# A change to a kernel

A Trainium2 kernel in Tile. Each change is traced through the code before it is run; then its result is given, and at the end why.

## The inputs

From the reference program:

~~~python
kernel_name = 'mk_conv_seq_d4_conv_nchw192_85d34d'
~~~

The reference program's inputs, by name, type and shape:

~~~text
x: float32 [4, 192, 56, 56]
L0_conv_bn_gamma: float32 [192]
L0_conv_bn_beta: float32 [192]
L0_conv_qkv_w: float32 [576, 192]
L0_conv_qkv_b: float32 [576]
L0_conv_dm_w: float32 [49, 64, 7, 7]
L0_conv_dm_b: float32 [49]
L0_conv_rel_bias: float32 [49, 6]
L0_conv_proj_w: float32 [192, 192]
L0_conv_proj_b: float32 [192]
L0_conv_c1_w: float32 [768, 192]
L0_conv_c1_b: float32 [768]
L0_conv_c2_w: float32 [192, 768]
L0_conv_c2_b: float32 [192]
L1_conv_wg1: float32 [32, 192]
L1_conv_bn2_g: float32 [32]
L1_conv_bn2_b: float32 [32]
L1_conv_bn2_m: float32 [32]
L1_conv_bn2_v: float32 [32]
L1_conv_wg2: float32 [32, 32]
L1_conv_bg2: float32 [32]
L1_conv_beta: float32 [1]
L1_conv_w1d: float32 [192, 192, 3]
L1_conv_b1d: float32 [192]
L1_conv_bn1_g: float32 [192]
L1_conv_bn1_b: float32 [192]
L1_conv_bn1_m: float32 [192]
L1_conv_bn1_v: float32 [192]
L2_conv_n1g: float32 [192]
L2_conv_n1b: float32 [192]
L2_conv_qkv_w: float32 [576, 192]
L2_conv_qkv_b: float32 [576]
L2_conv_temp: float32 [6, 1, 1]
L2_conv_rpb: float32 [225, 6]
L2_conv_proj_w: float32 [192, 192]
L2_conv_proj_b: float32 [192]
L2_conv_hft_w: float32 [192, 1, 3, 3]
L2_conv_hft_b: float32 [192]
L2_conv_n2g: float32 [192]
L2_conv_n2b: float32 [192]
L2_conv_fc1_w: float32 [768, 192]
L2_conv_fc1_b: float32 [768]
L2_conv_sgn_g: float32 [384]
L2_conv_sgn_b: float32 [384]
L2_conv_sg_w: float32 [384, 1, 3, 3]
L2_conv_sg_b: float32 [384]
L2_conv_fc2_w: float32 [192, 384]
L2_conv_fc2_b: float32 [192]
L3_conv_ln_w: float32 [192]
L3_conv_ln_b: float32 [192]
L3_conv_in_proj_w: float32 [384, 192]
L3_conv_conv_w: float32 [192, 1, 3, 3]
L3_conv_conv_b: float32 [192]
L3_conv_x_proj_w: float32 [4, 20, 192]
L3_conv_dt_proj_w: float32 [4, 192, 12]
L3_conv_dt_proj_b: float32 [4, 192]
L3_conv_A_log: float32 [4, 192, 4]
L3_conv_Ds: float32 [4, 192]
L3_conv_out_norm_w: float32 [192]
L3_conv_out_norm_b: float32 [192]
L3_conv_out_proj_w: float32 [192, 192]
~~~

## The kernel

This version passes the check below. Parts that the changes do not touch are left out, as marked.

~~~python
from contextlib import ExitStack
import numpy as np
import concourse.bacc as bacc
import concourse.bass as bass
import concourse.tile as tile
from concourse import mybir
from concourse.bass_utils import run_bass_kernel_spmd
from concourse.masks import make_identity
F32 = mybir.dt.float32
AF = mybir.ActivationFunctionType
ALU = mybir.AluOpType
AX = mybir.AxisListType
PSUM = bass.MemoryType.PSUM
DRAM = bass.MemoryType.DRAM
B, C, H, W = 4, 192, 56, 56
HW = H * W
HALF = 96
CH = 448
NCHUNK = HW // CH
EPS = 1e-5
HEADS, HD, WIN = 6, 32, 7
# ... lines 22 to 26 left out
WS, STRIDE, PADW = 8, 6, 62
NS, DTR, SCH = 4, 12, 784
NSC = HW // SCH
class Pack:
    def __init__(self, p):
        self.p, self.parts, self.at, self.n = p, [], {}, 0
# ... lines 33 to 37 left out
        self.at[name] = (self.n, a.shape)
# ... lines 39 to 64 left out
def pack_layer01(i):
# ... lines 66 to 88 left out
    conv = np.zeros((2, 64, 4, WIN, 2, K49), np.float32)
# ... lines 90 to 114 left out
def pack_layer2(i):
# ... lines 116 to 132 left out
    bias = g("rpb")[idx]
    p128.add("bias", np.tile(bias.transpose(0, 2, 1), (2, 1, 1)))
# ... lines 135 to 147 left out
    for at in (0, 32):
# ... lines 149 to 161 left out
    tiles = {}
# ... lines 163 to 168 left out
def pixels(ap):
    return ap.rearrange("(h p) n -> p h n", p=HALF)
def bcast(ap, axis, n):
    a = ap.unsqueeze(axis)
    shape = list(a.shape)
    shape[axis] = n
    return a.to_broadcast(shape)
def rows2(ap, w=W):
    return ap.rearrange("p (y x) -> p y x", x=w)
class Norm:
    def __init__(self, nc, pool, parts, groups):
# ... lines 180 to 182 left out
        self.eps = pool.tile([parts, 1], F32, name=f"eps_{parts}_{groups}")
        nc.vector.memset(self.eps, EPS)
    def __call__(self, work, psum, tag, src, out):
# ... lines 186 to 189 left out
        mean = psum.tile([P, CH], F32, name="ln_mean", tag=tag)
# ... lines 191 to 195 left out
        sq = work.tile([P, G, CH], F32, name="ln_sq", tag="ln_sq")
        nc.scalar.activation(sq, xc, AF.Square)
        var = psum.tile([P, CH], F32, name="ln_var", tag=tag)
        for k in range(G):
            nc.tensor.matmul(var, self.ones, sq[:, k], start=(k == 0), stop=(k == G - 1))
        rstd = work.tile([P, CH], F32, name="ln_rstd", tag="ln_rstd")
        nc.scalar.activation(rstd, var, AF.Sqrt, bias=self.eps)
        nc.vector.reciprocal(rstd, rstd)
        for k in range(G):
            nc.vector.tensor_mul(out[:, k], like(xc[:, k]), like(rstd))
def dwconv3(nc, dst, pad, w, b):
    for t in range(9):
        src = pad[:, t // 3 : t // 3 + H, t % 3 : t % 3 + W]
        if t == 0:
            nc.vector.tensor_scalar(dst, src, w[:, 0:1], b, ALU.mult, ALU.add)
        else:
            nc.vector.scalar_tensor_tensor(dst, src, w[:, t : t + 1], dst, ALU.mult, ALU.add)
def zero_border(nc, pad):
    n = H + 2
    nc.gpsimd.memset(pad[:, 0:1, :], 0.0)
    nc.gpsimd.memset(pad[:, n - 1 : n, :], 0.0)
    nc.gpsimd.memset(pad[:, 1 : n - 1, 0:1], 0.0)
    nc.gpsimd.memset(pad[:, 1 : n - 1, n - 1 : n], 0.0)
def layers01(tc, x_in, packs, aps, dst):
    nc = tc.nc
    with ExitStack() as ctx:
        const = ctx.enter_context(tc.tile_pool(name="a_const", bufs=1))
        dram = ctx.enter_context(tc.tile_pool(name="a_dram", bufs=1, space=DRAM))
# ... lines 224 to 228 left out
        with tc.tile_pool(name="a_stat", bufs=2) as sp:
            stats = sp.tile([HALF, 2, B * NCHUNK, nc.vector.BN_STATS_DIM], F32, name="stats", bufs=1)
            for b in range(B):
                xs = sp.tile([HALF, 2, HW], F32, name="xs")
                nc.sync.dma_start(xs, pixels(x_in[b]))
                for h in range(2):
                    for c in range(NCHUNK):
                        nc.vector.bn_stats(stats[:, h, b * NCHUNK + c, :], xs[:, h, c * CH : (c + 1) * CH])
# ... lines 237 to 255 left out
        with tc.tile_pool(name="a_ps0", bufs=1, space=PSUM) as ps0, tc.tile_pool(name="a_sb0", bufs=1) as sb0:
# ... lines 257 to 270 left out
            nc.vector.tensor_copy(bnr, bcast(bn_c, 2, 112))
# ... lines 272 to 298 left out
        with tc.tile_pool(name="a_zero", bufs=1) as zp:
# ... lines 300 to 304 left out
        xp = ctx.enter_context(tc.tile_pool(name="a_x", bufs=2))
        p1 = ctx.enter_context(tc.tile_pool(name="a_1", bufs=1))
        p2 = ctx.enter_context(tc.tile_pool(name="a_2", bufs=2))
        ps_conv = ctx.enter_context(tc.tile_pool(name="a_psc", bufs=2, space=PSUM))
        ps_t = ctx.enter_context(tc.tile_pool(name="a_pst", bufs=2, space=PSUM))
        ps_mm = ctx.enter_context(tc.tile_pool(name="a_psm", bufs=2, space=PSUM))
        ps_acc = ctx.enter_context(tc.tile_pool(name="a_psa", bufs=2, space=PSUM))
# ... lines 312 to 314 left out
        def begin(b):
            x = xp.tile([HALF, 2, HW], F32, name="x")
            nc.sync.dma_start(x, pixels(x_in[b]))
            xr = x.rearrange("p h (a y x) -> p h a y x", a=2, x=W)
            for c in range(7):
                xpc = p2.tile([HALF, 2, 4, 2, W], F32, name="xpc", tag="xpc")
                for h in range(2):
                    nc.scalar.copy(xpc[:, h].rearrange("p i a x -> p a i x"), xr[:, h, :, 4 * c : 4 * c + 4, :])
                vt = p2.tile([112, NG, 4, 64], F32, name="vt", tag="vt")
                for j in range(2):
                    pv = ps_mm.tile([112, 2, C], F32, name="pv", tag="mm")
                    for i in range(2):
                        for h in range(2):
                            nc.tensor.matmul(
                                pv[:, i],
                                xpc[:, h, 2 * j + i].rearrange("p a x -> p (a x)"),
                                w["a96.wv"][:, h],
                                start=(h == 0),
                                stop=(h == 1),
                            )
                    nc.vector.tensor_add(
                        vt[:, :, 2 * j : 2 * j + 2, :].rearrange("p g i c -> p i g c"),
                        pv.rearrange("p i (g c) -> p i g c", c=64),
                        bcast(v_bias, 1, 2).rearrange("p i (g c) -> p i g c", c=64),
                    )
                for a in range(2):
                    y0 = 3 + 28 * a + 4 * c
                    nc.sync.dma_start(
                        vmem[b % 2][:, 3 : 3 + W, y0 : y0 + 4, :].rearrange("g x y c -> x g (y c)"),
                        vt[56 * a : 56 * a + 56].rearrange("p g i c -> p g (i c)"),
                    )
            return x
        def logits(x, hd, attn, rsum, slot):
            q = qk_in[hd % 2]
            xr = x.rearrange("p h (i r x) -> p h i r x", r=2, x=W)
            for c in range(4):
                pq = ps_mm.tile([128, 7, W], F32, name="pqk", tag="mm")
# ... lines 352 to 360 left out
                for r in range(2):
                    i0 = 7 * c + 2 - r
                    s = slice(64 * r, 64 * r + 64)
                    nc.scalar.activation(
                        q[s, i0 : i0 + 7, 3 : 3 + W],
                        pq[s],
                        AF.Identity,
                        bias=qk_bias[s, hd : hd + 1],
                        scale=qk_scale[s],
                    )
            s98 = p2.tile([98, 14, 2, W], F32, name="s98", tag="s98")
            for c in range(4):
                pc = ps_conv.tile([98, 7, W], F32, name="pc")
                for m in range(4):
                    for dx in range(WIN):
                        t = m * WIN + dx
                        nc.tensor.matmul(
                            pc,
                            w["a128.conv"][:, t, :],
# ... lines 380 to 383 left out
                y0 = 7 * (c % 2)
                nc.scalar.activation(
                    s98[:, y0 : y0 + 7, c // 2, :], pc, AF.Identity, bias=rel_bias[:, hd : hd + 1]
                )
            for y0, n in ((0, 5), (5, 5), (10, 4)):
                pt = ps_t.tile([112, 5, 98], F32, name="pt")
                for i in range(n):
                    nc.tensor.transpose(
                        pt[:, i, :], s98[:, y0 + i].rearrange("p a x -> p (a x)"), ident[:98, :98]
                    )
                v = pt[:, :n, :].rearrange("p i (r k) -> p (i r) k", k=K49)
                mx = p2.tile([112, 10], F32, name="mx", tag="mx")
                nc.vector.tensor_reduce(mx[:, : 2 * n], v, AX.X, ALU.max)
                nc.vector.tensor_sub(attn[:, slot, 2 * y0 : 2 * (y0 + n), :], v, bcast(mx[:, : 2 * n], 2, K49))
            nc.scalar.activation(attn[:, slot], attn[:, slot], AF.Exp)
            nc.vector.tensor_reduce(rsum[:, slot], attn[:, slot], AX.X, ALU.add)
            nc.vector.reciprocal(rsum[:, slot], rsum[:, slot])
        def aggregate(b, g, attn, o, dxs):
            og = o[:, :, 64 * g : 64 * g + 64].rearrange("p y (h c) -> p y h c", c=HD)
            for dx in dxs:
# ... lines 404 to 409 left out
                for dy in range(WIN):
                    k = dy * WIN + dx
                    vv = v[:, dy : dy + 28, :].rearrange("p y (h c) -> p y h c", c=HD)
                    wt = bcast(attn[:, :, :, k].rearrange("p h y -> p y h"), 3, HD)
# ... lines 414 to 419 left out
        def normalize(g, rsum, o):
            og = o[:, :, 64 * g : 64 * g + 64].rearrange("p y (h c) -> p y h c", c=HD)
            nc.vector.tensor_mul(og, og, bcast(rsum.rearrange("p h y -> p y h"), 3, HD))
        def mlp(x, o):
            xr = x.rearrange("p h (a n) -> p h a n", a=2)
            for c in range(7):
                px = slice(4 * c * W, 4 * (c + 1) * W)
                ot = p2.tile([HALF, 2, 2, 4, W], F32, name="ot", tag="xpc")
                for h in range(2):
                    pt = ps_mm.tile([HALF, 4, 2, W], F32, name="pot", tag="mm")
                    for i in range(4):
                        nc.tensor.transpose(
                            pt[:, i].rearrange("p a x -> p (a x)"),
# ... lines 433 to 435 left out
                    nc.scalar.copy(ot[:, h].rearrange("p a i x -> p i a x"), pt)
                for h in range(2):
                    pp = ps_mm.tile([HALF, 2, CH // 2], F32, name="pp", tag="mm")
                    for k in range(2):
                        nc.tensor.matmul(
                            pp,
# ... lines 442 to 446 left out
                    nc.vector.scalar_tensor_tensor(
                        xr[:, h, :, px], pp, w["a96.proj_b"][:, h : h + 1], xr[:, h, :, px], ALU.add, ALU.add
                    )
                acc = [ps_acc.tile([HALF, 2, CH // 2], F32, name="pacc", tag="acc") for _ in range(2)]
                for m in range(6):
                    ph = ps_mm.tile([128, 2, CH // 2], F32, name="ph", tag="mm")
                    for k in range(2):
                        nc.tensor.matmul(
                            ph,
                            w["a96.c1T"][:, k, 128 * m : 128 * m + 128],
                            xr[:, k, :, px],
# ... lines 458 to 460 left out
                    hm = p2.tile([128, 2, CH // 2], F32, name="hm", tag="hm")
                    nc.scalar.activation(hm, ph, AF.Gelu, bias=w["a128.c1_b"][:, m : m + 1])
# ... lines 463 to 470 left out
                for h in range(2):
                    nc.vector.scalar_tensor_tensor(
                        xr[:, h, :, px], acc[h], w["a96.c2_b"][:, h : h + 1], xr[:, h, :, px], ALU.add, ALU.add
                    )
        def filters(x):
            gs = p1.tile([32, NCHUNK], F32, name="gs")
            for c in range(NCHUNK):
                pg = ps_mm.tile([32, CH], F32, name="pg", tag="mm")
                for h in range(2):
                    nc.tensor.matmul(
                        pg, w["a96.wg1T"][:, h], x[:, h, c * CH : (c + 1) * CH], start=(h == 0), stop=(h == 1)
                    )
                junk = p2.tile([32, CH], F32, name="junk", tag="hm")
                nc.scalar.activation(junk, pg, AF.Relu, bias=t2, scale=s2, accum_out=gs[:, c : c + 1])
# ... lines 485 to 487 left out
            px = ps_mm.tile([32, 1], F32, name="pxg", tag="mm")
            nc.tensor.matmul(px, w["a32.wg2T"], xg, start=True, stop=True)
            xt = p1.tile([32, 1], F32, name="xt")
            nc.scalar.activation(xt, px, AF.Tanh, bias=w["a32.bg2"])
# ... lines 492 to 494 left out
            psum_s = ps_mm.tile([32, 1], F32, name="pxs", tag="mm")
# ... lines 496 to 503 left out
            plo = ps_mm.tile([HALF, 32], F32, name="plo", tag="mm")
# ... lines 505 to 507 left out
            phi = ps_mm.tile([HALF, 32], F32, name="phi", tag="mm")
# ... lines 509 to 511 left out
            for h in range(2):
# ... lines 513 to 518 left out
                mm = p1.tile([HALF, 1], F32, name="m_max", tag="m_max")
                nc.vector.tensor_reduce(mm, mr, AX.X, ALU.max)
                nc.vector.scalar_tensor_tensor(m, mr, mm, m, ALU.is_equal, ALU.mult)
                pt = ps_mm.tile([32, HALF], F32, name="p_oh", tag="mm")
                nc.tensor.transpose(pt, m, ident[:HALF, :HALF])
                mt = p1.tile([32, HALF], F32, name="m_t", tag="m_t")
                nc.vector.tensor_copy(mt, pt)
                pf = ps_mm.tile([HALF, DCT * DCT], F32, name="p_f", tag="mm")
                nc.tensor.matmul(pf, mt, w["a32.basis"], start=True, stop=True)
                nc.vector.tensor_copy(filt[:, h], pf)
        def gate(b, x):
            yv = p1.tile([HALF, 2], F32, name="yv")
            for h in range(2):
                r1 = p1.tile([HALF, H * DCT], F32, name="pool_x")
                nc.vector.tensor_reduce(r1, x[:, h].rearrange("p (n i) -> p n i", i=H // DCT), AX.X, ALU.add)
                r2 = p1.tile([HALF, DCT * DCT], F32, name="pool_y")
                nc.vector.tensor_reduce(
                    r2.rearrange("p (a b) -> p a b", b=DCT),
                    r1.rearrange("p (a i b) -> p a b i", i=H // DCT, b=DCT),
# ... lines 538 to 544 left out
            py = ps_mm.tile([HALF, 2], F32, name="py", tag="mm")
# ... lines 546 to 557 left out
            for h in range(2):
                nc.scalar.activation(x[:, h], x[:, h], AF.Copy, scale=sc[:, h : h + 1])
            nc.sync.dma_start(pixels(dst[b]), x)
        units = [(b, g) for b in range(B) for g in range(NG)]
        xs, tiles = {}, {}
        def prepare(u, slot):
            b, g = units[u]
            if slot == 0:
                if g == 0:
                    xs[b] = begin(b)
# ... lines 568 to 575 left out
        for u, (b, g) in enumerate(units):
            if g == 0:
                o = p1.tile([112, 28, C], F32, name="o", tag="o")
            attn, rsum = tiles.pop(u)
# ... lines 580 to 586 left out
            if g == NG - 1:
                x = xs.pop(b)
# ... lines 589 to 592 left out
def strided(ap, step, n):
    return bass.AP(ap.tensor, ap.offset, [list(ap.ap[0]), [step, n]] + [list(d) for d in ap.ap[1:]])
def layer2(tc, src, packs, aps, dst):
    nc = tc.nc
    with ExitStack() as ctx:
        const = ctx.enter_context(tc.tile_pool(name="b_const", bufs=1))
# ... lines 599 to 605 left out
        with tc.tile_pool(name="b_ps0", bufs=1, space=PSUM) as ps0:
# ... lines 607 to 631 left out
        pp = ctx.enter_context(tc.tile_pool(name="b_p", bufs=1))
        for b in range(B):
            p = pp.tile([HALF, 2, HW], F32, name="p", tag="p")
            with ExitStack() as stage:
                l2_attention(nc, tc, stage, w, ident, ones, norm, src[b], p)
            with ExitStack() as stage:
                l2_mlp(nc, tc, stage, w, norm, norm_z, src[b], p, dst[b])
def l2_attention(nc, tc, stage, w, ident, ones, norm, src, p):
    p1 = stage.enter_context(tc.tile_pool(name="b_a1", bufs=1))
    p2 = stage.enter_context(tc.tile_pool(name="b_a2", bufs=2))
    ps = stage.enter_context(tc.tile_pool(name="b_aps", bufs=3, space=PSUM))
    ps1 = stage.enter_context(tc.tile_pool(name="b_aps1", bufs=1, space=PSUM))
    xn = p1.tile([97, 2, PADW, PADW], F32, name="xn")
    for k in range(2):
        nc.gpsimd.memset(xn[:, k], 0.0)
    nc.gpsimd.memset(xn[HALF:97, 0, 3 : 3 + H, 3 : 3 + W], 1.0)
# ... lines 648 to 650 left out
    for c in range(NCHUNK):
        xl = p2.tile([HALF, 2, 8, W], F32, name="xl", tag="xl")
        nc.sync.dma_start(xl.rearrange("p h y x -> p h (y x)"), pixels(src)[:, :, c * CH : (c + 1) * CH])
        norm(p2, ps, "mm", xl, xn[:HALF, :, 3 + 8 * c : 11 + 8 * c, 3 : 3 + W])
    def project(quads):
        nq = len(quads)
        xw = p2.tile([97, 2, 2, 4, 64], F32, name="xw", tag="xw")
        at = 0
        while at < nq:
            wy, t = divmod(quads[at], 5)
            n = min(nq - at, 5 - t)
            for k in range(2):
                for g in range(2):
                    y, x = STRIDE * (wy + 5 * g), STRIDE * 2 * t
                    nc.gpsimd.tensor_copy(
                        xw[:, k, g, 2 * at : 2 * (at + n)].rearrange("p w (y x) -> p w y x", x=WS),
                        strided(xn[:, k, y : y + WS, x : x + WS], STRIDE, 2 * n),
                    )
            at += n
        q, kk = (p2.tile([HALF, 2, 2, 4, 64], F32, name=n, tag=n) for n in ("q", "k"))
        for h in range(2):
            for wn, t in (("wq", q), ("wk", kk)):
                pq = ps.tile([HALF, 2, 4, 64], F32, name="pq", tag="mm")
# ... lines 674 to 682 left out
                if wn == "wq":
                    nc.scalar.activation(
                        t[:, h, :, : 2 * nq], pq[:, :, : 2 * nq], AF.Copy, scale=w["b96.temp"][:, h : h + 1]
                    )
                else:
                    nc.scalar.copy(t[:, h, :, : 2 * nq], pq[:, :, : 2 * nq])
        v = p2.tile([128, 2, 2, C], F32, name="v", tag="v")
        for i in range(nq):
            pv = ps.tile([128, 2, C], F32, name="pv", tag="mm")
# ... lines 692 to 703 left out
    def softmax(nq, q, kk, h):
        s = ps1.tile([128, 3, 512], F32, name="s", tag="s")
        for hd in range(3):
            c = slice(32 * hd, 32 * hd + 32)
# ... lines 708 to 718 left out
        nc.vector.tensor_add(
            ev,
            s[:, :, : 128 * nq].rearrange("p h (i j) -> p h i j", j=64),
            bcast(w["b128.bias"][:, 3 * h : 3 * h + 3], 2, 2 * nq),
# ... lines 723 to 725 left out
        nc.vector.tensor_sub(ev, ev, bcast(mx[:, :, : 2 * nq], 3, 64))
        nc.scalar.activation(ev, ev, AF.Exp)
        return e
    def values(quads, v, e, h):
        nq = len(quads)
        et = p2.tile([128, 2, 3, 128], F32, name="et", tag="et")
        for i in range(nq):
            pt = ps.tile([128, 3, 128], F32, name="pt", tag="mm")
            for hd in range(3):
                nc.tensor.transpose(
                    pt[:, hd], e[:, hd, 2 * i : 2 * i + 2].rearrange("p w j -> p (w j)"), ident
                )
            nc.scalar.copy(et[:, i], pt)
        for wx in range(2):
            r = slice(64 * wx, 64 * wx + 64)
            os = ps1.tile([HALF, 2, 2, 2, 64], F32, name=f"os{wx}", tag=f"os{wx}")
            for hd in range(3):
                c = slice(32 * hd, 32 * hd + 32)
# ... lines 744 to 761 left out
    before = None
    for q0 in range(0, 25, 2):
        quads = list(range(q0, min(q0 + 2, 25)))
        q, kk, v = project(quads)
        for h in range(2):
            e = softmax(len(quads), q, kk, h)
            if before is not None:
# ... lines 769 to 771 left out
    for h in range(2):
        o, s = (acc[:, h, j, 3 : 3 + H, 3 : 3 + W] for j in range(2))
        nc.vector.reciprocal(s, s)
        nc.vector.tensor_mul(o, o, s)
    for c in range(NCHUNK):
        for h in range(2):
            po = ps.tile([HALF, 8, W], F32, name="po", tag="mm")
            for k in range(2):
                nc.tensor.matmul(
                    po,
# ... lines 782 to 786 left out
            nc.scalar.activation(
                rows2(p[:, h, c * CH : (c + 1) * CH]), po, AF.Identity, bias=w["b96.proj_b"][:, h : h + 1]
            )
def l2_mlp(nc, tc, stage, w, norm, norm_z, src, p, dst):
    p1 = stage.enter_context(tc.tile_pool(name="b_m1", bufs=1))
    p2 = stage.enter_context(tc.tile_pool(name="b_m2", bufs=2))
    ps = stage.enter_context(tc.tile_pool(name="b_mps", bufs=6, space=PSUM))
    F = W + 2
    def chunk(c):
        return slice(c * CH, (c + 1) * CH)
# ... lines 797 to 806 left out
    def add_up(t, u, n):
        m = n // 2
        uv = bcast(u.rearrange("p (y x) -> p y x", x=m), 3, 2)
        for r in range(2):
            v = t.rearrange("p (y r x s) -> p y r x s", r=2, x=m, s=2)[:, :, r]
            nc.vector.tensor_add(v, v, uv)
# ... lines 813 to 819 left out
    pad = p1.tile([HALF, 2, F, F], F32, name="pad", tag="pad")
    sv = s2.rearrange("p (h y x) -> p h y x", h=2, x=W // 2)
    for h in range(2):
        zero_border(nc, pad[:, h])
        pv = p[:, h].rearrange("p (y r x s) -> p y r x s", r=2, x=W // 2, s=2)
        for r in range(2):
            nc.vector.tensor_sub(
                pad[:, h, 1 + r : 1 + H : 2, 1 : 1 + W].rearrange("p y (x s) -> p y x s", s=2),
                pv[:, :, r],
                bcast(sv[:, h], 3, 2),
            )
    gate = p1.tile([HALF, 2, HW], F32, name="gate", tag="big")
    for h in range(2):
        dwconv3(nc, rows2(gate[:, h]), pad[:, h], w["b96.hft_w"][:, h], w["b96.hft_b"][:, h : h + 1])
        nc.scalar.activation(gate[:, h], gate[:, h], AF.Sigmoid)
        nc.vector.tensor_mul(p[:, h], p[:, h], gate[:, h])
    xn = p1.tile([HALF, 2, HW], F32, name="xn2", tag="pad")
    for c in range(NCHUNK):
        xl = p2.tile([HALF, 2, CH], F32, name="xl2", tag="xl2")
        nc.sync.dma_start(xl, pixels(src)[:, :, chunk(c)])
        nc.gpsimd.tensor_add(p[:, :, chunk(c)], p[:, :, chunk(c)], xl)
        norm(p2, ps, "mm", p[:, :, chunk(c)], xn[:, :, chunk(c)])
    def fc1(m, c):
        pz = ps.tile([128, CH], F32, name="pz", tag="mm")
        for k in range(2):
            nc.tensor.matmul(
                pz,
                w["b96.fc1T"][:, k, 128 * m : 128 * m + 128],
                xn[:, k, chunk(c)],
# ... lines 849 to 851 left out
        return pz
# ... lines 853 to 855 left out
    for c in range(NCHUNK):
        for m in range(3):
            nc.scalar.activation(
                z2[:, m, 1 + 8 * c : 9 + 8 * c, 1 : 1 + W],
                rows2(fc1(3 + m, c)),
                AF.Gelu,
                bias=w["b128.fc1_b"][:, 3 + m : 4 + m],
            )
    for c in range(NCHUNK):
        zc = z2[:, :, 1 + 8 * c : 9 + 8 * c, 1 : 1 + W]
        norm_z(p2, ps, "mm", zc, zc)
        for m in range(3):
            nc.scalar.activation(
                zc[:, m],
                zc[:, m],
                AF.Identity,
                bias=w["b128.sgn_b"][:, m : m + 1],
                scale=w["b128.sgn_g"][:, m : m + 1],
            )
    g = p1.tile([128, 3, HW], F32, name="g", tag="big")
    for m in range(3):
        dwconv3(nc, rows2(g[:, m]), z2[:, m], w["b128.sg_w"][:, m], w["b128.sg_b"][:, m : m + 1])
    for c in range(NCHUNK):
        z1 = p2.tile([128, 3, CH], F32, name="z1", tag="ln_xc")
        for m in range(3):
            nc.scalar.activation(z1[:, m], fc1(m, c), AF.Gelu, bias=w["b128.fc1_b"][:, m : m + 1])
        nc.gpsimd.tensor_mul(z1, z1, g[:, :, chunk(c)])
        out = p2.tile([HALF, 2, CH], F32, name="out2", tag="xl2")
        for h in range(2):
            po = ps.tile([HALF, CH], F32, name="po2", tag="mm")
            for m in range(3):
                nc.tensor.matmul(
                    po, w["b128.fc2T"][:, m, HALF * h : HALF * h + HALF], z1[:, m], start=(m == 0), stop=(m == 2)
                )
            nc.vector.scalar_tensor_tensor(
                out[:, h], po, w["b96.fc2_b"][:, h : h + 1], p[:, h, chunk(c)], ALU.add, ALU.add
            )
        nc.sync.dma_start(pixels(dst)[:, :, chunk(c)], out)
def layer3(tc, src, packs, aps, dst):
    nc = tc.nc
    with ExitStack() as ctx:
        const = ctx.enter_context(tc.tile_pool(name="c_const", bufs=1))
        dram = ctx.enter_context(tc.tile_pool(name="c_dram", bufs=1, space=DRAM))
        w = load_packs(nc, const, packs, aps)
        inT = w["c96.inT"]
        in_b = const.tile([HALF, 4], F32, name="in_b")
        with tc.tile_pool(name="c_ps0", bufs=1, space=PSUM) as ps0:
            pb = ps0.tile([HALF, 4], F32, name="pb")
            for m in range(4):
                for k in range(2):
                    nc.tensor.matmul(
                        pb[:, m : m + 1],
                        inT[:, k, HALF * m : HALF * m + HALF],
                        w["c96.ln_b"][:, k : k + 1],
                        start=(k == 0),
                        stop=(k == 1),
                    )
            nc.vector.tensor_copy(in_b, pb)
        for k in range(2):
            nc.vector.tensor_scalar_mul(inT[:, k], inT[:, k], w["c96.ln_w"][:, k : k + 1])
        a_neg = const.tile([128, 4, 6], F32, name="a_neg")
        nc.scalar.activation(a_neg, w["c128.A_log"], AF.Exp)
        nc.vector.tensor_scalar_mul(a_neg, a_neg, -1.0)
        d_sum = const.tile([HALF, 2], F32, name="d_sum")
        nc.vector.tensor_reduce(d_sum, w["c96.Ds"], AX.X, ALU.add)
        ones = const.tile([HALF, HALF], F32, name="c_ones")
        nc.vector.memset(ones, 1.0 / C)
        eps = const.tile([HALF, 1], F32, name="c_eps")
        nc.vector.memset(eps, EPS)
        ident = const.tile([HALF, HALF], F32, name="c_ident")
        make_identity(nc, ident)
        diag = const.tile([HALF, 2, 9, HALF], F32, name="diag")
        for h in range(2):
            for t in range(9):
# ... lines 930 to 941 stand in the diff
        last = per.tile([128, 2, 6], F32, name="last")
        prods = [[dram.tile([40, HW], F32, name=f"prod{b}_{o}") for o in range(2)] for b in range(B)]
# ... lines 944 to 1071 stand in the diff
            for s in range(2)
            for o in range(2)
            for c in (range(NSC) if s == 0 else reversed(range(NSC)))
        ]
        loaded, sized = {}, {}
        def load(t):
            b, o, s, c = steps[t]
            px = slice(c * SCH, (c + 1) * SCH)
            m = prods[b][o]
            dr = p2.tile([64, SCH], F32, name="dr", tag="dr")
            for h in range(2):
                nc.sync.dma_start(dr[32 * h : 32 * h + DTR], m[20 * s : 20 * s + DTR, px])
            bc = []
            for i in range(2):
                r = 20 * s + DTR + NS * i
                v = p2.tile([128, SCH], F32, name=f"bc{i}", tag=f"bc{i}")
                nc.sync.dma_start(v, bcast(m[r : r + NS, px], 1, 32))
                bc.append(v)
            loaded[t] = (dr, *bc)
        def sizes(t):
            b, o, s, c = steps[t]
            px = slice(c * SCH, (c + 1) * SCH)
            dr, b_, c_ = loaded.pop(t)
            dts, dus = [], []
            k = o + 2 * s
            for h in range(2):
                dts.append(p2.tile([HALF, SCH], F32, name=f"dt{h}", tag=f"dt{h}"))
                dus.append(p2.tile([HALF, SCH], F32, name=f"du{h}", tag=f"du{h}"))
            for a in range(2):
                cols = slice(a * SC2, (a + 1) * SC2)
                pds = [ps.tile([HALF, SC2], F32, name="pd", tag="mm") for h in range(2)]
                for h in range(2):
                    nc.tensor.matmul(
                        pds[h],
                        w["c128.dtw"][32 * h : 32 * h + DTR, k, HALF * h : HALF * h + HALF],
                        dr[32 * h : 32 * h + DTR, cols],
                        start=True,
                        stop=True,
                    )
                for h in range(2):
                    nc.scalar.activation(dts[h][:, cols], pds[h], AF.Softplus, bias=w["c96.dt_b"][:, h, k : k + 1])
            exp_set()
            sized[t] = (dts, dus, b_, c_)
            def mul(h):
                u = us[b % 2]
                if o == 0:
                    nc.vector.tensor_mul(dus[h], dts[h], u[:, h, px])
                else:
                    uv = u[:, h].rearrange("p (y x) -> p x y", x=W)[:, px.start // H : px.stop // H]
                    nc.vector.tensor_mul(rows2(dus[h], H), rows2(dts[h], H), uv)
            return mul
        groups = [(t, h, j) for t in range(len(steps)) for h in range(2) for j in range(3)]
        reps = {}
        def rep(tiles, key, pool, tag):
            t, h, j = key
            r = slice(32 * j, 32 * j + 32)
            pr = pool.tile([128, 1024], F32, name=tag, tag=tag)
            for lo, hi in ((0, 512), (512, SCH)):
                yield nc.tensor.matmul(
                    pr[:, lo:hi], w["c96.rep"][r], tiles[h][r, lo:hi], start=True, stop=True
                )
            reps[tag, key] = pr[:, :SCH]
        def repeat(i):
            parts = []
            if i >= 0:
                parts.append(rep(sized[groups[i][0]][1], groups[i], ps_u, "rep_u"))
            if i + AHEAD < len(groups):
                key = groups[i + AHEAD]
                parts.append(rep(sized[key[0]][0], key, ps_d, "rep_d"))
            for _ in range(3):
                for p in parts:
                    next(p, None)
            if i + AHEAD < len(groups):
                t, h, j = key
                b, o, s, c = steps[t]
                da = p2.tile([128, SCH], F32, name="da", tag="da", bufs=AHEAD + 1)
                g = 3 * h + j
                k = o + 2 * s
                nc.scalar.activation(da, reps.pop(("rep_d", key)), AF.Exp, scale=a_neg[:, k, g : g + 1])
                reps["da", key] = da
        def add_y(t, h, hs):
            b, o, s, c = steps[t]
            px = slice(c * SCH, (c + 1) * SCH)
            u = us[b % 2]
            for a in range(2):
                py = ps.tile([HALF, SC2], F32, name="py", tag="mm")
                cols = slice(a * SC2, (a + 1) * SC2)
                for j in range(3):
                    nc.tensor.matmul(
                        py[32 * j : 32 * j + 32], w["c128.sum"], hs[j][:, cols], start=True, stop=True
                    )
                pa = slice(px.start + a * SC2, px.start + (a + 1) * SC2)
                if o == 0 and s == 0:
                    nc.vector.scalar_tensor_tensor(
                        y[:, h, pa], u[:, h, pa], d_sum[:, h : h + 1], py, ALU.mult, ALU.add
                    )
                elif o == 0:
                    nc.vector.tensor_add(y[:, h, pa], y[:, h, pa], py)
                else:
                    yv = y[:, h].rearrange("p (y x) -> p x y", x=W)[:, pa.start // H : pa.stop // H]
                    nc.vector.tensor_add(yv, yv, rows2(py, H))
        def run(gen, n=None):
            while n is None or n > 0:
                if next(gen, gen) is gen:
                    return
                if n is not None:
# ... lines 1178 to 1184 stand in the diff
                mul(h)
# ... lines 1186 to 1199 stand in the diff
                    load(t + 1)
                if (h, j) == (0, 2) and t + 1 < len(steps):
                    mul = sizes(t + 1)
                dts, dus, b_, c_ = sized[t]
                repeat(i)
# ... lines 1205 to 1212 stand in the diff
                head = c == (NSC - 1 if s else 0)
                nc.vector.tensor_tensor_scan(st[:, r], da[:, r], st[:, r], 0.0 if head else l0, ALU.mult, ALU.add)
                nc.gpsimd.tensor_copy(l1, st[:, 0:1] if s else st[:, SCH - 1 : SCH])
                nc.gpsimd.tensor_mul(st, st, c_)
                hs.append(st)
                if j == 2:
                    waiting.append((i + 2, t, h, hs))
                    hs = []
                while waiting and waiting[0][0] <= i:
                    add_y(*waiting.pop(0)[1:])
# ... lines 1223 to 1238 stand in the diff
        return nc.dram_tensor(name, shape, F32, kind="ExternalInput").ap()
    x = dram_in("x", [B, C, HW])
    aps = [{n: dram_in(n, [p.p, p.n]) for n, p in layer.items()} for layer in packs]
    aps[0].update({n: dram_in(n, list(a.shape)) for n, a in extra.items()})
    out = nc.dram_tensor("out", [B, C, HW], F32, kind="ExternalOutput").ap()
    with tile.TileContext(nc) as tc:
        with tc.tile_pool(name="between", bufs=1, space=DRAM) as dram:
            x1 = [dram.tile([C, HW], F32, name=f"x1_{b}") for b in range(B)]
            x2 = [dram.tile([C, HW], F32, name=f"x2_{b}") for b in range(B)]
            layers01(tc, [x[b] for b in range(B)], packs[0], aps[0], x1)
            layer2(tc, x1, packs[1], aps[1], x2)
            layer3(tc, x2, packs[2], aps[2], [out[b] for b in range(B)])
    return nc
def kernel(**inputs):
    x = np.asarray(inputs["x"])
    layer01, extra = pack_layer01(inputs)
    packs = [layer01, pack_layer2(inputs), pack_layer3(inputs)]
    arrays = {"x": np.ascontiguousarray(x.reshape(B, C, HW)), **extra}
    for layer in packs:
        arrays.update({n: p.array() for n, p in layer.items()})
    nc = build(packs, extra)
    res = run_bass_kernel_spmd(nc, [arrays], core_ids=[0])
    return np.asarray(res.results[0]["out"]).reshape(B, C, H, W)
~~~

## The check

Each version is built for the chip and then run in the instruction-level simulator with its race detector on. The run must end, and the outputs must be finite and agree with the reference within bounds. A version can fail by a data race, a semaphore race, a deadlock, NaN or inf, wrong values, a read of memory that it has not written, or a refusal by the build. The simulator fills memory that was never written with NaN and refuses most reads of bytes that still belong to an earlier tile. Tile gives a tile its slot at its first write; tiles of one tag take their slots in the order in which the code first writes them, while other ready work may be reordered; a deadlock over slots is found when the kernel is built.

## Change 1, to the kernel above

~~~diff
--- before.py
+++ after.py
@@ -930,12 +930,11 @@
                 nc.vector.tensor_scalar_mul(diag[:, h, t], ident, w["c96.conv_w"][:, h, t : t + 1])
         per = ctx.enter_context(tc.tile_pool(name="c_per", bufs=1))
         p2 = ctx.enter_context(tc.tile_pool(name="c_2", bufs=2))
-        ps = ctx.enter_context(tc.tile_pool(name="c_ps", bufs=4, space=PSUM))
+        ps = ctx.enter_context(tc.tile_pool(name="c_ps", bufs=3, space=PSUM))
+        ps_c = ctx.enter_context(tc.tile_pool(name="c_psc", bufs=1, space=PSUM))
         ps_u = ctx.enter_context(tc.tile_pool(name="c_psu", bufs=1, space=PSUM))
         ps_d = ctx.enter_context(tc.tile_pool(name="c_psd", bufs=1, space=PSUM))
         SC2 = SCH // 2
-        R7 = 7
-        CP = R7 * W
         AHEAD = 2
         us = [per.tile([HALF, 2, HW], F32, name=f"u{i}") for i in range(2)]
         y = per.tile([HALF, 2, HW], F32, name="y")
@@ -944,128 +943,146 @@
         zmem = [dram.tile([C, HW], F32, name=f"zmem{b}") for b in range(B)]
         def exp_set():
             nc.scalar.preload_act_table_set("natural_log_exp_and_others")
-        def layer_norm(x, out, n):
-            mean = ps.tile([HALF, 512], F32, name="ln_mean", tag="mm")[:, :n]
+        def layer_norm(x, out):
+            mean = ps.tile([HALF, CH], F32, name="ln_mean", tag="mm")
             for k in range(2):
                 nc.tensor.matmul(mean, ones, x[:, k], start=(k == 0), stop=(k == 1))
             nc.vector.tensor_sub(out, x, bcast(mean, 1, 2))
-            sq = p2.tile([HALF, 2, 504], F32, name="ln_sq", tag="sq", bufs=1)[:, :, :n]
+            sq = p2.tile([HALF, 2, CH], F32, name="ln_sq", tag="sq")
             nc.scalar.activation(sq, out, AF.Square)
             yield
-            var = ps.tile([HALF, 512], F32, name="ln_var", tag="mm")[:, :n]
+            var = ps.tile([HALF, CH], F32, name="ln_var", tag="mm")
             for k in range(2):
                 nc.tensor.matmul(var, ones, sq[:, k], start=(k == 0), stop=(k == 1))
-            rstd = p2.tile([HALF, 504], F32, name="ln_rstd", tag="rstd", bufs=1)[:, :n]
-            nc.scalar.activation(rstd, var, AF.Ln, bias=eps)
-            nc.scalar.activation(rstd, rstd, AF.Exp, scale=-0.5)
-            nc.vector.tensor_mul(out, out, bcast(rstd, 1, 2))
-        def begin(b):
+            nc.scalar.activation(var, var, AF.Ln, bias=eps)
+            nc.scalar.activation(var, var, AF.Exp, scale=-0.5)
+            nc.vector.tensor_mul(out, out, bcast(var, 1, 2))
+            yield
+        pads = {}
+        def begin(b, c):
             u = us[b % 2]
-            for c in range(H // R7):
-                y0, y1 = max(R7 * c - 1, 0), min(R7 * c + R7 + 1, H)
-                n = (y1 - y0) * W
-                at = y0 - (R7 * c - 1)
-                xl = p2.tile([HALF, 2, 504], F32, name="xl", tag="xl")[:, :, :n]
-                nc.sync.dma_start(xl, pixels(src[b])[:, :, y0 * W : y1 * W])
-                pad = p2.tile([HALF, 2, R7 + 2, W + 2], F32, name="pad3", tag="pad", bufs=1)
-                nc.gpsimd.memset(pad[:, :, :, 0 : W + 2 : W + 1], 0.0)
-                if c == 0:
-                    nc.gpsimd.memset(pad[:, :, 0], 0.0)
-                if y1 == H:
-                    nc.gpsimd.memset(pad[:, :, R7 + 1], 0.0)
+            xl = p2.tile([HALF, 2, CH], F32, name="xl", tag="xl")
+            nc.sync.dma_start(xl, pixels(src[b])[:, :, c * CH : (c + 1) * CH])
+            pad = p2.tile([HALF, 2, 11, W + 2], F32, name="pad3", tag="pad")
+            pads[b, c] = pad
+            nc.gpsimd.memset(pad[:, :, :, 0 : W + 2 : W + 1], 0.0)
+            if c == 0:
+                nc.gpsimd.memset(pad[:, :, 1], 0.0)
+            if c == NCHUNK - 1:
+                nc.gpsimd.memset(pad[:, :, 10], 0.0)
+            yield
+            xn = p2.tile([HALF, 2, CH], F32, name="xn3", tag="xn")
+            yield from layer_norm(xl, xn)
+            for m in range(2):
+                px = ps.tile([HALF, CH], F32, name="px", tag="mm")
+                for k in range(2):
+                    nc.tensor.matmul(
+                        px, inT[:, k, HALF * m : HALF * m + HALF], xn[:, k], start=(k == 0), stop=(k == 1)
+                    )
+                nc.scalar.activation(
+                    pad[:, m, 2:10, 1 : 1 + W], rows2(px), AF.Identity, bias=in_b[:, m : m + 1]
+                )
                 yield
-                xn = p2.tile([HALF, 2, 504], F32, name="xn3", tag="xn")[:, :, :n]
-                yield from layer_norm(xl, xn, n)
+            if c > 0:
+                nc.gpsimd.tensor_copy(pad[:, :, 0:2, 1 : 1 + W], pads.pop((b, c - 1))[:, :, 8:10, 1 : 1 + W])
+            y0, y1 = max(8 * c - 1, 0), 8 * c + (8 if c == NCHUNK - 1 else 7)
+            n = y1 - y0
+            at = y0 - (8 * c - 1)
+            px = slice(y0 * W, y1 * W)
+            zt = p2.tile([HALF, 2, CH], F32, name="zt", tag="zt")
+            for h in range(2):
+                pz = ps.tile([HALF, CH], F32, name="pz3", tag="mm")
+                for k in range(2):
+                    nc.tensor.matmul(
+                        pz,
+                        inT[:, k, HALF * (2 + h) : HALF * (3 + h)],
+                        xn[:, k],
+                        start=(k == 0),
+                        stop=(k == 1),
+                    )
+                nc.scalar.activation(zt[:, h], pz, AF.Identity, bias=in_b[:, 2 + h : 3 + h])
                 yield
-                for m in range(2):
-                    px = ps.tile([HALF, 512], F32, name="px", tag="mm")[:, :n]
-                    for k in range(2):
-                        nc.tensor.matmul(
-                            px, inT[:, k, HALF * m : HALF * m + HALF], xn[:, k], start=(k == 0), stop=(k == 1)
-                        )
-                    nc.scalar.activation(
-                        pad[:, m, at : at + y1 - y0, 1 : 1 + W], rows2(px), AF.Identity, bias=in_b[:, m : m + 1]
-                    )
+            for h in range(2):
+                pc = ps_c.tile([HALF, 512], F32, name="pconv", tag="conv")[:, : n * W]
+                for t in range(9):
+                    nc.tensor.matmul(
+                        rows2(pc),
+                        diag[:, h, t],
+                        pad[:, h, at + t // 3 : at + t // 3 + n, t % 3 : t % 3 + W],
+                        start=(t == 0),
+                        stop=(t == 8),
+                    )
+                    if t % 3 == 2 and t < 8:
+                        yield
+                nc.scalar.activation(u[:, h, px], pc, AF.Identity, bias=w["c96.conv_b"][:, h : h + 1])
                 yield
-                zo = (R7 * c - y0) * W
-                zt = p2.tile([HALF, 2, CP], F32, name="zt", tag="zt", bufs=1)
-                pc = []
-                for h in range(2):
-                    px = ps.tile([HALF, CP], F32, name="px", tag="mm")
-                    for k in range(2):
-                        nc.tensor.matmul(
-                            px,
-                            inT[:, k, HALF * (2 + h) : HALF * (3 + h)],
-                            xn[:, k, zo : zo + CP],
-                            start=(k == 0),
-                            stop=(k == 1),
-                        )
-                    nc.scalar.activation(zt[:, h], px, AF.Silu, bias=in_b[:, 2 + h : 3 + h])
-                for h in range(2):
-                    px = ps.tile([HALF, R7, W], F32, name="pconv", tag="mm")
-                    for t in range(9):
-                        nc.tensor.matmul(
-                            px,
-                            diag[:, h, t],
-                            pad[:, h, t // 3 : t // 3 + R7, t % 3 : t % 3 + W],
-                            start=(t == 0),
-                            stop=(t == 8),
-                        )
-                    nc.scalar.activation(
-                        rows2(u[:, h, c * CP : (c + 1) * CP]), px, AF.Silu, bias=w["c96.conv_b"][:, h : h + 1]
-                    )
-                exp_set()
-                nc.sync.dma_start(pixels(zmem[b])[:, :, c * CP : (c + 1) * CP], zt)
+            nc.scalar.activation(u[:, :, px], u[:, :, px], AF.Silu)
+            nc.scalar.activation(zt, zt, AF.Silu)
+            exp_set()
+            yield
+            nc.sync.dma_start(pixels(zmem[b])[:, :, c * CH : (c + 1) * CH], zt)
+            yield from product(b, 0, px, u[:, :, px])
+        def begin_columns(b, c):
+            uv = us[b % 2].rearrange("p h (y x) -> p h x y", x=W)[:, :, 8 * c : 8 * c + 8]
+            yield from product(b, 1, slice(c * CH, (c + 1) * CH), uv)
+        def product(b, o, px, u):
+            n = px.stop - px.start
+            pp = ps.tile([40, 512], F32, name="pxp", tag="mm")[:, :n]
+            for k in range(2):
+                nc.tensor.matmul(pp, w["c96.xpT"][:, k, o], u[:, k], start=(k == 0), stop=(k == 1))
+            t = p2.tile([40, 512], F32, name="pt", tag="pt")[:, :n]
+            nc.scalar.copy(t, pp)
+            yield
+            nc.sync.dma_start(prods[b][o][:, px], t)
+        def final(b, c):
+            px = slice(c * CH, (c + 1) * CH)
+            xl = p2.tile([HALF, 2, CH], F32, name="xl3", tag="xl")
+            nc.sync.dma_start(xl, pixels(src[b])[:, :, px])
+            sz = p2.tile([HALF, 2, CH], F32, name="sz", tag="zt")
+            nc.sync.dma_start(sz, pixels(zmem[b])[:, :, px])
+            yn = p2.tile([HALF, 2, CH], F32, name="yn", tag="xn")
+            yield from layer_norm(y[:, :, px], yn)
+            for h in range(2):
+                nc.scalar.activation(
+                    yn[:, h],
+                    yn[:, h],
+                    AF.Identity,
+                    bias=w["c96.out_norm_b"][:, h : h + 1],
+                    scale=w["c96.out_norm_w"][:, h : h + 1],
+                )
+            nc.gpsimd.tensor_mul(yn, yn, sz)
+            yield
+            for h in range(2):
+                po = ps.tile([HALF, CH], F32, name="po", tag="mm")
+                for k in range(2):
+                    nc.tensor.matmul(
+                        po,
+                        w["c96.outT"][:, k, HALF * h : HALF * h + HALF],
+                        yn[:, k],
+                        start=(k == 0),
+                        stop=(k == 1),
+                    )
+                nc.vector.tensor_add(xl[:, h], xl[:, h], po)
                 yield
-                product(b, 0, c)
-                yield
-            for c in range(W // R7):
-                product(b, 1, c)
-                yield
-        def product(b, o, c):
-            u = us[b % 2]
-            px = ps.tile([40, CP], F32, name="pxp", tag="mm")
-            for k in range(2):
-                if o == 0:
-                    v = u[:, k, c * CP : (c + 1) * CP]
-                else:
-                    v = u[:, k].rearrange("p (y x) -> p x y", x=W)[:, c * R7 : (c + 1) * R7]
-                nc.tensor.matmul(px, w["c96.xpT"][:, k, o], v, start=(k == 0), stop=(k == 1))
-            t = p2.tile([40, CP], F32, name="pt", tag="pt")
-            nc.scalar.copy(t, px)
-            nc.sync.dma_start(prods[b][o][:, c * CP : (c + 1) * CP], t)
-        def final(b):
-            for c in range(H // R7):
-                px = slice(c * CP, (c + 1) * CP)
-                xl = p2.tile([HALF, 2, 504], F32, name="xl3", tag="xl")[:, :, :CP]
-                nc.sync.dma_start(xl, pixels(src[b])[:, :, px])
-                sz = p2.tile([HALF, 2, CP], F32, name="sz", tag="sz", bufs=1)
-                nc.sync.dma_start(sz, pixels(zmem[b])[:, :, px])
-                yn = p2.tile([HALF, 2, 504], F32, name="yn", tag="xn")[:, :, :CP]
-                yield from layer_norm(y[:, :, px], yn, CP)
-                for h in range(2):
-                    nc.scalar.activation(
-                        yn[:, h],
-                        yn[:, h],
-                        AF.Identity,
-                        bias=w["c96.out_norm_b"][:, h : h + 1],
-                        scale=w["c96.out_norm_w"][:, h : h + 1],
-                    )
-                yield
-                nc.vector.tensor_mul(yn, yn, sz)
-                for h in range(2):
-                    po = ps.tile([HALF, CP], F32, name="po", tag="mm")
-                    for k in range(2):
-                        nc.tensor.matmul(
-                            po,
-                            w["c96.outT"][:, k, HALF * h : HALF * h + HALF],
-                            yn[:, k],
-                            start=(k == 0),
-                            stop=(k == 1),
-                        )
-                    nc.vector.tensor_add(xl[:, h], xl[:, h], po)
-                nc.sync.dma_start(pixels(dst[b])[:, :, px], xl)
-                yield
+            nc.sync.dma_start(pixels(dst[b])[:, :, px], xl)
+        def chain(gens, depth):
+            gens = list(gens)
+            active = []
+            while gens or active:
+                while gens and len(active) < depth:
+                    active.append(gens.pop(0))
+                    if len(active) > 1:
+                        break
+                for g in list(active):
+                    if next(g, g) is g:
+                        active.remove(g)
+                    else:
+                        yield
+        def begin_all(b, depth):
+            yield from chain((begin(b, c) for c in range(NCHUNK)), depth)
+            yield from chain((begin_columns(b, c) for c in range(NCHUNK)), depth)
+        def final_all(b, depth):
+            yield from chain((final(b, c) for c in range(NCHUNK)), depth)
         steps = [
             (b, o, s, c)
             for b in range(B)
@@ -1178,7 +1195,7 @@
                     n -= 1
         with tc.manual_schedule(engines={mybir.EngineType.PE, mybir.EngineType.Activation, mybir.EngineType.DVE, mybir.EngineType.Pool}):
             exp_set()
-            run(begin(0))
+            run(begin_all(0, 2))
             load(0)
             mul = sizes(0)
             for h in range(2):
@@ -1186,14 +1203,13 @@
             load(1)
             for i in range(-AHEAD, 0):
                 repeat(i)
-            ahead, behind, hs, waiting = iter(()), iter(()), [], []
+            ahead, behind, hs, waiting, quota = iter(()), iter(()), [], [], 0.0
             for i, key in enumerate(groups):
                 t, h, j = key
                 b, o, s, c = steps[t]
-                first = 6 * 4 * NSC * b
-                at = i - first
+                at = i - 6 * 4 * NSC * b
                 if at == 0:
-                    ahead = begin(b + 1) if b + 1 < B else iter(())
+                    ahead = begin_all(b + 1, 1) if b + 1 < B else iter(())
                 if (h, j) == (0, 0) and 0 < t < len(steps) - 1:
                     if steps[t + 1][0] != b:
                         run(ahead)
@@ -1205,8 +1221,7 @@
                 da = reps.pop(("da", key))
                 g = 3 * h + j
                 st = p2.tile([128, SCH], F32, name="st", tag="st", bufs=6)
-                ru = reps.pop(("rep_u", key))
-                nc.vector.tensor_mul(st, ru, b_)
+                nc.vector.tensor_mul(st, reps.pop(("rep_u", key)), b_)
                 r = slice(None, None, -1 if s else 1)
                 l0 = last[:, t % 2, g : g + 1]
                 l1 = last[:, (t + 1) % 2, g : g + 1]
@@ -1223,16 +1238,22 @@
                 if t + 1 < len(steps) and h == 1 and j < 2:
                     mul(j)
                 if at == 1 and b > 0:
-                    behind = final(b - 1)
-                if at > 0:
-                    run(behind, 3 if at < 4 else 1)
-                if at > 12:
-                    run(ahead, 1)
+                    behind = final_all(b - 1, 1)
+                if 0 < at < 4:
+                    run(behind, 4)
+                elif 4 <= at < 16:
+                    run(behind, 2)
+                else:
+                    run(behind)
+                    quota += 1.45
+                    while quota >= 1:
+                        run(ahead, 1)
+                        quota -= 1
                 if h == 1 and j == 2:
                     del sized[t]
             while waiting:
                 add_y(*waiting.pop(0)[1:])
-            run(final(B - 1))
+            run(final_all(B - 1, 2))
 def build(packs, extra):
     nc = bacc.Bacc("TRN2", target_bir_lowering=False, num_devices=1)
     def dram_in(name, shape):
~~~

### Trace

1. The hunks, in order:
 - PSUM pools: `ps` goes from 4 buffers to 3, and a new `ps_c` has one buffer (tag "conv"). `R7` and `CP` go.
 - `layer_norm` uses `CH` = 448 columns, works on `var` in PSUM in place, and ends with a yield.
 - `begin(b, c)` handles one 8-row chunk. Its pad tile `[96, 2, 11, 58]` keeps tag "pad" but loses `bufs=1`. It is stored in `pads` and read by the next chunk.
 - `product`, `begin_columns` and `final` become per-chunk generators; z uses tag "zt".
 - `chain`, `begin_all` and `final_all` interleave the generators.
 - The prologue runs `begin_all(0, 2)`; inside the loop depth is 1; the ending runs `final_all(B - 1, 2)`.
 - `ru` is inlined, and the pacing of `behind` and `ahead` changes, with `quota`.

2. PSUM banks. "mm" takes 3, "conv" 1, and "rep_u" and "rep_d" are `[128, 1024]` fp32 = 4096 bytes = 2 banks each. 3 + 1 + 2 + 2 = 8, the chip's number. The largest "mm" tile is 512 fp32, one bank. `sizes` holds two "mm" tiles at a time, within 3. Space closes.

3. Pad indices. Pad row r holds image row 8c - 2 + r. The write `pad[:, m, 2:10, 1 : 1 + W]` covers rows 8c to 8c+7.
 - c = 0: y0 = 0, y1 = 7, n = 7, at = 1. Rows 1 to 9 are read; row 1 is zeroed by `memset(pad[:, :, 1], 0.0)`, and row 0 is not read.
 - c = 3: y0 = 23, y1 = 31, n = 8, at = 0. Rows 0 to 9 are read; rows 0:2 come from the previous pad's rows 8:10, image rows 22 and 23, as they should.
 - c = 6: y0 = 47, y1 = 56, n = 9, at = 0. Rows 0 to 10 are read; row 10 is zeroed. n * W = 504, inside 512.
 The edge columns are zeroed on all 11 rows. Values and initialisation are right.

4. Operand legality. `activation(var, var, AF.Ln, ...)` reads and writes fp32 PSUM on ScalarE, which the Trainium skill's PSUM page allows for 4-byte dtypes. `tensor_mul(out, out, bcast(var, 1, 2))` has one PSUM input, within that page's limit for VectorE. The new Pool operations, `tensor_copy` of pad rows and `tensor_mul(yn, yn, sz)`, touch SBUF only. Legal.

5. How does `chain` order two chunks at depth 2? With `active` empty, the inner loop appends chunk 0 (length 1, no break), then chunk 1 (length 2, break). Both start in the same pass, in lockstep, chunk 0 first in each pass. The break gives no stagger at this depth.

 The yields in `begin` are: 1 after the memsets, 2 in `layer_norm`, 2 for x, 2 for z, 3 per h in the convolution (t = 2, t = 5, and after the activation) = 6, 1 after SiLU, 1 in `product`. The total is 15, the same for every c. In pass 16 chunk 0 ends, then chunk 1 ends in that same pass, since the loop walks `list(active)`. Next, chunks 2 and 3 both start. The pairs are (0,1), (2,3), (4,5), (6).

6. First pair and the pad handoff. Pass 1: chunk 0's memsets, then chunk 1's memsets, so pad0 and pad1 take the two slots of "pad" (pool `c_2` has `bufs=2` and the tile no longer overrides it). Chunk 0's x activations are traced in passes 4 and 5. Chunk 1's copy from pad0 is in its pass 6. The write precedes the read, so this pair closes.

7. Second pair: are slots free when pad2 and pad3 are first written? Pass 1 of the pair, chunk 2: `nc.gpsimd.memset(pad[:, :, :, 0 : W + 2 : W + 1], 0.0)` takes pad0's slot. All accessors of pad0 (chunk 0's convolution, chunk 1's copy) are earlier; this is free in time.

 Same pass, chunk 3: the same memset is pad3's first write and needs pad1's slot. The accessors of pad1 include chunk 2's `pads.pop((b, c - 1))[:, :, 8:10, 1 : 1 + W]`, that is `pads.pop((0, 1))`, issued in chunk 2's pass 6. A slot is released only after all accessors of its tile.

 So pad3's memset waits for chunk 2's `tensor_copy`. Both are Pool instructions. The code places the memset in pass 1 and the copy in pass 6, so the memset is ahead on the Pool queue.

8. Could reordering let the copy go first? The section stands under `tc.manual_schedule(engines={... mybir.EngineType.Pool})`, and the list names Pool along with PE, Activation and DVE, so Pool keeps the written order. The PSUM page of the Trainium skill states that GpSimdE's queue is strict FIFO. The copy cannot pass the waiting memset, and the memset cannot begin before the copy ends: a cycle on one engine. Nor can pad3 take another slot: the other one holds pad2, still needed by chunk 2's convolution and by chunk 3's own copy.

9. Other double-buffered tags in lockstep. "xl", "xn", "zt", "sq" and "pt" hold one live tile per active chunk, two at depth 2, and no chunk reads a tile of its predecessor under these names. In "mm", mean, var, px, pz and pxp each are consumed within the step that writes them. The "conv" tile spans three steps: chunk 2 starts it in a step before chunk 3 starts its own with `bufs=1`. Both chunks write their first three matmuls in the same pass: chunk 2's taps 0 to 2, then chunk 3's taps 0 to 2, which need the one conv slot. That slot is released after chunk 2's tap 8 and its activation, two passes later on PE, behind chunk 3's matmul.

 This applies already to chunks 0 and 1: chunk 1's first conv matmul stands on PE ahead of chunk 0's tap 3, and PE is also in the manual list. So a second cycle arises, in the first pair, independent of the pad one.

10. The paced part runs at depth 1. `behind`: 5 yields per chunk, 35 in all; 12 by at = 3, so chunks 0 to 2 of `y` are read before the first `add_y` at at = 4 overwrites pixels 0:784. By at = 9, 24 steps are issued, so chunks up to 4 are read before the write at at = 10; by at = 15, 36 steps cover everything. No stale read of `y` arises.

11. Weighing. The shapes, banks, halo rows and pacing hold. Two slot cycles stand in `begin_all(0, 2)`: the single "conv" buffer shared by two lockstep chunks on PE, and pad1's slot wanted by pad3 before chunk 2's copy on Pool. Both follow from the written order in a section whose engine order is fixed, so they do not depend on timing. The forecast is that building finds a deadlock over slots, the conv tile's being met first.

Verdict before the run: it deadlocks (chance of passing: 5 in 100).

### Result

The version deadlocked.

~~~text
DeadlockException: Deadlock detected!
Tile xl_23263 (needed by I-23264, InstDMACopy from kernel.py::965) is waiting for a slot of tag 'xl' (without tag= or offset=, a tile's tag is its name) of pool 'c_2' (bufs=2); all of that tag's slots are held by xl_23129, xl_23133.
Tile pad3_23131 (needed by I-23132, InstMemset from kernel.py::968) is waiting for a slot of tag 'pad' of pool 'c_2' (bufs=2); all of that tag's slots are held by pad3_22997, pad3_23002.
Tile pconv_23069 (needed by I-23070, InstMatmult from kernel.py::1008) is waiting for a slot of tag 'conv' of pool 'c_psc' (bufs=1); all of that tag's slots are held by pconv_23065.
If the tiles on a line above must be live at the same time, raise bufs= for their tag or give some of them another tag.
  line 1280, in kernel: nc = build(packs, extra)
  line 1265, in build: with tile.TileContext(nc) as tc:
~~~

## Trying a fix

Step 9 found the first fault: `pconv_23069`, apparently chunk 1's, waits for the one `conv` slot held by chunk 0's `pconv_23065`. The `pad3_23131` and `xl_23263` lines queue behind it; step 7's pad cycle remains hidden. Staggering `begin` chunks in `chain` cures both while keeping depth 2.

~~~diff
--- before.py
+++ after.py
@@ -1066,12 +1066,12 @@
                 yield
             nc.sync.dma_start(pixels(dst[b])[:, :, px], xl)
-        def chain(gens, depth):
+        def chain(gens, depth, gap=0):
             gens = list(gens)
-            active = []
+            active, wait = [], 0
             while gens or active:
-                while gens and len(active) < depth:
+                while gens and len(active) < depth and wait <= 0:
                     active.append(gens.pop(0))
-                    if len(active) > 1:
-                        break
+                    wait = gap
+                wait -= 1
                 for g in list(active):
                     if next(g, g) is g:
@@ -1080,5 +1080,5 @@
                         yield
         def begin_all(b, depth):
-            yield from chain((begin(b, c) for c in range(NCHUNK)), depth)
+            yield from chain((begin(b, c) for c in range(NCHUNK)), depth, 8)
             yield from chain((begin_columns(b, c) for c in range(NCHUNK)), depth)
         def final_all(b, depth):
~~~

A chunk convolves in its passes 8 to 13 and ends in 16. Started 8 passes later, the next chunk first needs `conv` in pass 16. Its pad copy comes in pass 14, before the third chunk's memset in pass 17, so both slots are free in written order. At depth 1 the yield count is unchanged, and column and final chunks keep their pairing. No memory is added; values never yet run remain the main risk. Chance of passing: 87 in 100.

The patched version passed the check.

The pass confirms that staggering the `begin` chunks ends the slot deadlock; the patched version was not run on a chip. It cures the order itself: chunk 1's first tap now follows chunk 0's second activation. It gives up the lockstep, not the overlap of two chunks. By the pass counts a lag of six would separate the convolutions. A second `conv` buffer would need a bank from another pool, since all eight are taken, and would leave the pad cycle of steps 7 and 8.

## Why change 1 failed

The deciding rule is that a tile's first write, on an engine whose written order is fixed, must not stand ahead of work on that engine that the release of its slot waits for, directly or through other engines. It comes from the `manual_schedule` line, which lists PE, and from the message. Before the change, `begin(0)` ran alone: each chunk wrote all nine taps and the activation of a convolution with no yield between them, so no other chunk's tap could come in between.

On a chip. The build stops while the instructions are being ordered, so no program exists and nothing reaches a chip.

The trace in hindsight. Step 9 decided it: two lockstep chunks and one conv slot, already in the first pair.

Step 6's "this pair closes" is true of the pad handoff alone, since that same pair stops at its convolution. Step 7 has one false statement: pad0's slot "is free in time". Chunk 0's convolution never ends, so both pad slots stay held.

The pad cycle of steps 7 and 8 is sound by the written order, but the reported stop lies earlier, so no run showed it. The patched version lacks it: chunk 3's memset comes beside chunk 2's pass 9, after the copy in pass 6. Step 8 took from its name that `manual_schedule` keeps order; the stuck conv line agrees. The counts of 15 yields, 8 banks and 35 yields of `final` hold.

To carry over. When generators are interleaved under a fixed engine order, list for each tag how many tiles are open across a yield, and compare that with `bufs` at the exact step where each generator makes its first write to the tag. An excess deadlocks where the release waits for work that stands behind that write.
